# A change to a kernel

A Trainium2 kernel in raw Bass. Each change is traced through the code before it is run; then its result is given, and at the end why.

## The inputs

From the reference program:

~~~python
kernel_name = 'mk_seq_postln_d1_jaxref_r4_5884d6'
~~~

The reference program's inputs, by name, type and shape:

~~~text
L0_attn_x: float32 [4, 2048, 256]
L0_attn_W_in: float32 [256, 1024]
L0_attn_conv_w: float32 [512, 4]
L0_attn_conv_b: float32 [512]
L0_attn_W_x: float32 [512, 48]
L0_attn_W_dt: float32 [16, 512]
L0_attn_b_dt: float32 [512]
L0_attn_A_log: float32 [512, 16]
L0_attn_D: float32 [512]
L0_attn_W_out: float32 [512, 256]
L0_ffn_w_gate: int32 [768, 256]
L0_ffn_w_up: int32 [768, 256]
L0_ffn_w_down: int32 [256, 768]
~~~

## The kernel

This version passes the check below. Parts that the changes do not touch are left out, as marked.

~~~python
from contextlib import ExitStack
import numpy as np
import concourse.bass as bass
from concourse import mybir
F32 = mybir.dt.float32
F32R = mybir.dt.float32r
F16 = mybir.dt.float16
I32 = mybir.dt.int32
ALU = mybir.AluOpType
ACT = mybir.ActivationFunctionType
P = 128
T = 512
TT = T // P
KCONV = 4
HALO = KCONV - 1
LN_EPS = 1e-5
W_SCALE = 1.0 / 127.0
EXP_SET = "natural_log_exp_and_others"
SILU_SET = "silu_and_others"
FILL_AT = {"xin2": (2, 2), "xin3": (5, 7), "yt0": (6,), "yt1": (9,), "conv0": (10,), "o0": (10, 10, 13, 13),
           "o1": (13, 13, 14, 14), "conv1": (14,), "o2": (17, 17, 17, 18), "o3": (18, 18, 18, 18), "conv2": (19,),
           "res0": (20, 20), "res1": (23, 24), "x1t0": (26,), "conv3": (26,), "x1t1": (28,), "res2": (31, 31),
# ... lines 23 to 28 left out
FILLS = list(FILL_AT)
FRONT = ("xin", "conv", "res", "dtb", "ct", "dt")
BANK = {"xin2": 1, "xin3": 0, "yt0": 1, "yt1": 1, "conv0": 0, "o0": 1, "o1": 0, "conv1": 1, "o2": 1, "o3": 0,
        "conv2": 0, "res0": 1, "res1": 0, "x1t0": 1, "conv3": 0, "x1t1": 0, "res2": 1, "gate0": 0, "res3": 1,
        "gate1": 1, "gate2": 0, "gate3": 1, "gate4": 0, "gate5": 1, "up0": 1, "dtb": 0, "up1": 0, "up2": 1, "dt0": 0,
        "ct": 1, "up3": 1, "up4": 0, "dt1": 1, "up5": 0, "dt2": 1, "dt3": 0, "down0": 1, "xin0": 0, "down1": 1,
        "down2": 0, "down3": 1, "xin1": 0}
F_FILLS = sorted((name for name in FILLS if name.rstrip("0123456789") in FRONT), key=lambda name: FILL_AT[name][-1])
K_FILLS = sorted((name for name in FILLS if name not in F_FILLS), key=lambda name: FILL_AT[name][-1])
NK = len(K_FILLS)
K_AT = {name: n for n, name in enumerate(K_FILLS)}
FILL_BANKS = 2
EARLY_FILL = {"xin0": (0, 0), "xin1": (1, 3), "xin2": (5, 5), "xin3": (7, 7), "conv0": (4,), "conv1": (8,),
              "conv2": (14,), "conv3": (21,)}
EARLY_READ = {"xin0": 1, "xin1": 4, "xin2": 8, "xin3": 9, "conv0": 5.5, "conv1": 10, "conv2": 15, "conv3": 23}
UPPER = LOWER = 2
TURN_AT, WEIGH_AT, ADD_AT, BACK_AT = (4, 4, 6, 7), (5, 7), (5, 7), (7, 9)
GT = 4
READ_AT = {"xin0": -6.5, "conv0": 13.5, "res0": 25, "xin1": 2, "conv1": 16, "res1": 26, "xin2": 4.5, "conv2": 23,
           "res2": 32.5, "xin3": 9, "conv3": 28.5, "res3": 35, "dtb": 45, "ct": 47, "dt0": 48.5, "dt1": 50.5,
           "dt2": 52, "dt3": 54, "yt0": 8, "yt1": 10, "o0": 13.5, "o1": 14.5, "o2": 19, "o3": 19, "x1t0": 27.5,
           "x1t1": 29.5, "gate0": 36, "up0": 45.5, "gate1": 37, "up1": 45.5, "gate2": 38.5, "up2": 45.5,
           "gate3": 39.5, "up3": 48, "gate4": 40, "up4": 48, "gate5": 41, "up5": 50, "down0": 54, "down1": 59.5,
           "down2": 61.5, "down3": 63}
BEAT = {"soft exp": [48.5, 51, 56.5, 56.5], "soft ln": [49, 51.5, 57, 59.5], "add u": [52, 55, 60, 63],
        "times u": [53, 56, 63, 63], "x1 cut": [29, 35], "x1 low": [30.5, 31.5], "y upper": [5.5, 6.5],
        "times z": [8, 11, 13, 17], "mean": [21, 64], "rstd": [22, 79], "shift": [24, 90],
        "square": [(21, 21, 21, 21), (64, 65, 67, 76)], "norm": [(25, 26, 26, 26), (94, 100, 104, 104)],
        "halo": -23.5, "silu uz": [31, 32.5], "silu gate": [43.5, 45]}
FIRST_FILLS = ["xin0", "xin1", "xin2", "xin3", "conv2", "conv0", "conv1", "conv3", "dtb", "dt0", "dt1", "ct", "dt2", "dt3"]
FIRST_RES = ["o0", "o1", "o2", "o3"]
FIRST_CONVS = [2, 0, 1, 3]
DIAGONAL = FIRST_CONVS[0]
WARM = 20
CAST_AT, WEIGHT_PARTS = 13, 9
FIRST_AT = {name: n for n, name in enumerate(FIRST_FILLS)}
FIRST_BANKS = FILL_BANKS + 4
assert sorted(FIRST_FILLS + ["res0", "res1", "res2", "res3"]) == sorted(F_FILLS)
STORE_AT = max(int(BEAT["norm"][1][-1]) + 1 - 64, 0)
AHEAD = 2
DBU = 4
HOLD = (0, 3)
SILUS = sorted(int(BEAT[name][0]) for name in ("silu uz", "silu gate"))
assert all(start <= BEAT[name][1] <= int(start) + AHEAD + 0.5 for name in ("silu uz", "silu gate") for start in BEAT[name][:1])
assert not [at for kind in ("soft exp", "soft ln", "rstd") for at in BEAT[kind] for start, end in (BEAT["silu uz"], BEAT["silu gate"])
            if start < at % 64 <= end]
assert all(b - a > AHEAD + 1 for a, b in zip(SILUS, SILUS[1:]))
assert all(len(at) == TT and at[-1] <= BEAT["rstd"][n] for n, at in enumerate(BEAT["square"]))
AFTER_SILU = [start + AHEAD + 1 for start in SILUS]
HELD = {start + 1 + HOLD[n]: start + AHEAD for n, start in enumerate(SILUS) if HOLD[n]}
assert all(last < product < 64 and product - last <= DBU for product, last in HELD.items())
SLOTS = (0, 0.5)
def due(names, beat):
    return [name for name in names if READ_AT[name] == beat]
def fill_at(c, name):
    return EARLY_FILL[name] if c == 1 and name in EARLY_FILL else FILL_AT[name]
def read_at(c, name):
    return EARLY_READ[name] if c == 1 and name in EARLY_READ else READ_AT[name]
def halo_at(c):
    return max(BEAT["halo"], 0) if c == 1 else BEAT["halo"]
def fronts(i, beat, chunks):
    return [(c, beat + 64 * (i + 1 - c)) for c in (i + 1, i + 2) if c < chunks]
def state_due(at, i, beat):
    n, off = divmod(beat - at, 4)
    if off:
        return None
    return (i, n) if n >= 0 else (i - 1, n + 16)
def in_steps(at, beat, first, last):
    return not (first if beat < at else last)
def rows_due(kind, which, beat):
    return [t for t, at in enumerate(BEAT[kind][which]) if at == beat]
def tiles_due(kind, beat):
    return [n for n, at in enumerate(BEAT[kind]) if at == beat]
def mamba_swiglu(nc, x, x_t, w_in, conv_w, conv_b, w_x, w_dt, b_dt, a_log, d_skip, w_out, w_gate_t, w_up_t,
                 w_down_t, out):
    rows, DM = x.shape
    DI = w_out.shape[0]
    NS = a_log.shape[1]
    R = w_dt.shape[0]
    HID = w_down_t.shape[0]
    SEQ = 2048
    NCH = rows // T
    PER_SEQ = SEQ // T
    KK, DB, HB = DM // P, DI // P, HID // P
    NH = NS * DB
    NUP, NLOW = NS * UPPER, NS * LOWER
    NSUM = (NS - 1) * LOWER
    HALF = UPPER * P
    DP = DB // 2
    PIECE = 2
    NB = NS // PIECE
    SLIDE = PER_SEQ * NS // 2 - 1
# ... lines 121 to 123 left out
    XB, XC = 32, 64
    XD = P
    GROUP = P // KCONV
    GROUPS = P // GROUP
# ... lines 128 to 130 left out
    b_rows = nc.dram_tensor("b_rows", [2, NS, T], F32, kind="Internal").ap()
    with ExitStack() as ctx:
        def sb(name, shape, dt=F32):
            return ctx.enter_context(nc.sbuf_tensor(name, shape, dt))
        def bank(name):
            return ctx.enter_context(nc.psum_tensor(name, [P, T], F32))
        def sem(name):
            return ctx.enter_context(nc.semaphore(name))
# ... lines 139 to 156 left out
        z = sb("z", [P, 2, DB, T])
        delta = sb("delta", [P, 2, DB, T])
        du = sb("du", [P, 2, DB, T])
        xd = sb("xd", [XD, T])
        ct = sb("ct", [P, 2, TT, NS])
# ... lines 162 to 178 left out
        ht_upper, ht_lower = bank("ht_upper"), bank("ht_lower")
        y_upper = [bank(f"y_upper{n}") for n in range(2)]
        fill_banks = [bank(f"fill{n}") for n in range(FILL_BANKS)]
        win_loaded, res_loaded = sem("win_loaded"), sem("res_loaded")
        conv_loaded, w_loaded = sem("conv_loaded"), sem("w_loaded")
        small_loaded = sem("small_loaded")
        ones_set, wdt_zero = sem("ones_set"), sem("wdt_zero")
        ident_zero, ident_ready, tiles_set = sem("ident_zero"), sem("ident_ready"), sem("tiles_set")
        taps_ready, a_exp, a_ready, w_ready = sem("taps_ready"), sem("a_exp"), sem("a_ready"), sem("w_ready")
        da_ready, dbu_ready, h_ready = sem("da_ready"), sem("dbu_ready"), sem("h_ready")
        upper_turned, lower_turned = sem("upper_turned"), sem("lower_turned")
        gt_ready, gt_back, upper_done = sem("gt_ready"), sem("gt_back"), sem("upper_done")
        acc_begun, acc_done = sem("acc_begun"), sem("acc_done")
        first_loaded = [sem(f"first_loaded{m}") for m in range(DB)]
        direct_loaded, direct_ready = sem("direct_loaded"), sem("direct_ready")
        eye_ready, xs_loaded = sem("eye_ready"), sem("xs_loaded")
        xt_loaded, xin_ready = sem("xt_loaded"), sem("xin_ready")
        xin_filled, conv_filled, res_filled, dt_filled = [sem(f"{name}_filled") for name in ("xin", "conv", "res", "dt")]
        res_raw, conv_raw, u_ready, z_ready = sem("res_raw"), sem("conv_raw"), sem("u_ready"), sem("z_ready")
        first_res_ready, first_res_raw = sem("first_res_ready"), sem("first_res_raw")
        first_b_ready, rows_set = sem("first_b_ready"), sem("rows_set")
        xd_ready, ct_ready, dt_abs = sem("xd_ready"), sem("ct_ready"), sem("dt_abs")
        dt_exp, dt_ln = sem("dt_exp"), sem("dt_ln")
        relu_ready = sem("relu_ready")
        delta_ready, du_ready, b_written = sem("delta_ready"), sem("du_ready"), sem("b_written")
        b_loaded = [sem(f"b_loaded{n}") for n in range(2)]
        xr_loaded = [sem(f"xr_loaded{n}") for n in range(2)]
        kp_ready, diag_ready = sem("kp_ready"), sem("diag_ready")
        lower_done, res1_done = sem("lower_done"), sem("res1_done")
        upper_copied, lower_copied = sem("upper_copied"), sem("lower_copied")
        high_cut, high_ready, low_ready = sem("high_cut"), sem("high_ready"), sem("low_ready")
        gate_raw, gate_ready, hid_ready = sem("gate_raw"), sem("gate_ready"), sem("hid_ready")
        res2_done = sem("res2_done")
        mean_ready, sq_done = [[sem(f"{name}{n}") for n in range(2)] for name in ("mean_ready", "sq_done")]
        rstd_step, nmr_ready = [[sem(f"{name}{n}") for n in range(2)] for name in ("rstd_step", "nmr_ready")]
        tail_filled, y_tile = sem("tail_filled"), sem("y_tile")
        x1_ready = sem("x1_ready")
        o_ready, out_stored = sem("o_ready"), sem("out_stored")
        block = ctx.enter_context(nc.Block())
        def integers(n):
            flat = (kb[:, KK:KK + 3, :].rearrange("p n t -> p (n t)"), z[:, 1, :, :].rearrange("p m t -> p (m t)"))[n]
            return flat[:, 0:KK * HID].rearrange("p (k n) -> p k n", k=KK)
        def row_of_b(n):
            return acc[:, 0, n, 0:P]
        def high16(k):
            return kb[:, HB - KK + k, :].bitcast(F16)[:, 0:T]
        squares = kb[:, HB - 1, :].bitcast(mybir.dt.bfloat16).rearrange("p (t d) -> p t d", t=TT)
        def xt_place(c):
            return kb[:, 0:KK, :] if isinstance(c, int) and c == 1 else xt_s[:, :, :]
        def tap_rows(c, m, rows):
            if isinstance(c, int) and c == 0 and m:
                return h[rows, m // 2, :, 0:T]
            return xs[rows, :, :]
        def after(eng, semaphore, value):
            if not isinstance(value, int) or value > 0:
                eng.wait_ge(semaphore, value)
        def fill_bank(name):
            return fill_banks[BANK[name]]
        def front_bank(c, name):
            if isinstance(c, int) and c == 0:
                return (y_upper + fill_banks + [ht_upper, ht_lower])[FIRST_AT[name] % FIRST_BANKS]
            return fill_bank(name)
        def filled(c, name):
            kind = name.rstrip("0123456789")
            signal = {"xin": xin_filled, "conv": conv_filled, "res": res_filled}.get(kind, dt_filled)
            group = ("dtb", "ct", "dt") if signal is dt_filled else (kind,)
            order = [n for n in (FIRST_FILLS if c == 0 else F_FILLS) if n.rstrip("0123456789") in group]
            return signal, (c - (kind == "res")) * len(order) + order.index(name) + 1
        def ahead(beat):
            for start in SILUS:
                if start < beat <= start + AHEAD:
                    return beat - start - 1
            return None
        spare = da + fill_banks + [ht_upper, ht_lower] + y_upper
        DA0, DA1, FILL0, FILL1, HT0, HT1, TURN, YF = range(8)
        TAIL = {"y2": DA0, "y3": DA1, "o0": FILL1, "o1": HT0, "o2": HT1, "x0": YF, "o3": TURN,
                "g0 0": FILL1, "u0 0": HT0, "x1": DA0, "g0 1": HT1, "u0 1": TURN, "g0 2": DA1, "u0 2": FILL0,
                "g1 0": YF, "u1 0": DA0, "g1 1": FILL1, "u1 1": HT0, "g1 2": HT1, "u1 2": TURN,
                "d0": DA1, "d1": FILL0, "d2": YF, "d3": DA0}
        LAST, LPAR = NCH - 1, (NCH - 1) % 2
        HALFT = T // 2
        NPAIR = HB // 2
        def tail_bank(name):
            return spare[TAIL[name]]
        def wait_tail(eng, name):
            eng.wait_ge(tail_filled, list(TAIL).index(name) + 1)
        def tile(t):
            return slice(t * P, (t + 1) * P)
        def half_of(t):
            return slice(t * HALFT, (t + 1) * HALFT)
        def h_at(c, n):
            return SLIDE - (c % PER_SEQ * (NS // 2) + n // 2)
        def h_times(c, n, m, first, last):
            return h[:, n % 2, m, h_at(c, n) + first:h_at(c, n) + last]
        def h_end(c, n, m):
            return h_times(c, n, m, T - 1, T)
        def tail_high(t):
            return h[:, 0, t, HALFT:T].bitcast(F16).rearrange("p (k t) -> p k t", k=KK)
        def steps(step):
            for i in range(NCH):
                step(i, i % 2)
        @block.sync
        def _(sp):
            def load_xt(c):
                sp.dma_start(xt_place(c), xt_v[:, :, bass.ds(c * T, T)]).then_inc(xt_loaded, 16)
            def tokens(flat, start):
                return flat[bass.ds(start, T * DM)].rearrange("(t p d) -> p t d", p=P, t=TT)
            def load_x(c, par):
                sp.dma_start(xr[:, par, :, :], tokens(x_flat, c * (T * DM))).then_inc(xr_loaded[par], 16)
            def store(c, par):
                sp.wait_ge(o_ready, TT * (c + 1))
                sp.dma_start(tokens(out_flat, c * (T * DM)), xr[:, par, :, :]).then_inc(out_stored, 16)
            def shift_xin(c, m):
                if m == 0 or isinstance(c, int) and c == 0:
                    sp.wait_ge(xin_ready, c * (DB + 1) + (m + 2))
                else:
                    sp.wait_ge(*filled(c, f"conv{m - 1}"))
                for k in range(0, KCONV, 2 if isinstance(c, int) and c == 0 else 1):
                    sp.dma_start(tap_rows(c, m, slice(k, P, KCONV)), xin[:, m, k:k + T])\
                        .then_inc(first_loaded[m] if isinstance(c, int) and c == 0 else xs_loaded, 16)
            def write_b(c):
                for half in range(2):
                    after(sp, b_loaded[half], 8 * NB * (c - 1))
                after(sp, xd_ready, 2 * c + 2)
                sp.dma_start(b_rows[c % 2, :, :], xd[XB:XB + NS, :]).then_inc(b_written, 16)
            def spread_b(c, p, later=0):
                if p == 0:
                    after(sp, b_written, c * 16 + 16 * (later + 1))
                    if later:
                        after(sp, dbu_ready, (c * 8 + (NB - 1)) * (NH // 8))
                else:
                    after(sp, dbu_ready, c * NH + (later * NH + (p - 1) * PIECE * DB))
                sp.dma_start(brep[:, p % 2, :, :],
                             b_rows[(c + later) % 2, p * PIECE:(p + 1) * PIECE, :].partition_broadcast(P))\
                    .then_inc(b_loaded[p % 2], 16)
# ... lines 314 to 385 left out
        def _(pe):
            def taken(c, name):
                kind, n = name.rstrip("0123456789"), int(name[-1]) if name[-1].isdigit() else 0
                return {"xin": (xin_ready, c * (DB + 1) + n + 2), "conv": (conv_raw, c * DB + n + 1),
                        "res": (res_raw, (c - 1) * DB + n + 1), "dtb": (xd_ready, 2 * c + 2), "ct": (ct_ready, c + 1),
                        "dt": (dt_abs, c * DB + n + 1), "yt": (lower_copied, c * DP + n + 1),
                        "o": (res1_done, c * TT + n + 1), "x1t": (low_ready, c * KK + n + 1),
                        "gate": (gate_raw, c * HB + n + 1), "up": (hid_ready, c * HB + n + 1),
                        "down": (res2_done, (c + 1) * TT + n + 1), "first": (first_res_raw, n + 1)}[kind]
# ... lines 395 to 409 left out
            def wait_bank(c, name):
                if (c, name) in held_before and held_before[c, name]:
                    pe.wait_ge(*taken(*held_before[c, name]))
                elif (c, name) in held_before:
                    wait_first([n for n in FIRST_FILLS if front_bank(0, n) is front_bank(c, name)][-1])
                elif FIRST_AT[name] >= FIRST_BANKS:
                    wait_first(FIRST_FILLS[FIRST_AT[name] - FIRST_BANKS])
            def wait_first(held):
                signal, count = taken(0, held)
                pe.wait_ge(signal, FIRST_CONVS.index(int(held[-1])) + 1 if held[:4] == "conv" else count)
            def in_proj(c, name, m, k):
                if k == 0:
                    pe.wait_ge(xt_loaded, 16 * (c + 1))
                    wait_bank(c, name)
                mm = nc.tensor.matmul(front_bank(c, name)[:, :], win_s[:, k, m * P:(m + 1) * P], xt_place(c)[:, k, :],
                                      start=(k == 0), stop=(k == KK - 1))
                if k == KK - 1:
                    mm.then_inc(filled(c, name)[0], 1)
            def conv(c, name, m):
                if isinstance(c, int) and c == 0:
                    pe.wait_ge(first_loaded[m], 16 * KCONV)
                else:
                    if m + 1 < DB:
                        pe.wait_ge(xin_ready, c * (DB + 1) + (m + 3))
                    pe.wait_ge(xs_loaded, 16 * KCONV * DB * (c - 1) + 16 * KCONV * (m + 1))
                wait_bank(c, name)
                for g in range(GROUPS):
                    mm = nc.tensor.matmul(front_bank(c, name)[g * GROUP:(g + 1) * GROUP, :], taps[:, m, g, :],
                                          tap_rows(c, m, slice(0, P))[:, g, :], start=True, stop=True)
                mm.then_inc(conv_filled, 1)
            def direct_conv():
                wait_bank(0, f"conv{DIAGONAL}")
                pe.wait_ge(direct_ready, KCONV)
                pe.wait_ge(xin_ready, DIAGONAL + 2)
                for k in range(KCONV):
                    mm = nc.tensor.matmul(front_bank(0, f"conv{DIAGONAL}")[:, :], direct_d[:, k, :], xin[:, DIAGONAL, k:k + T],
                                          start=(k == 0), stop=(k == KCONV - 1))
                mm.then_inc(conv_filled, 1)
# ... lines 448 to 459 left out
            def turn_c(c):
                pe.wait_ge(xd_ready, 2 * c + 2)
                wait_bank(c, "ct")
                for t in range(TT):
                    mm = nc.tensor.transpose(front_bank(c, "ct")[:, t * NS:(t + 1) * NS],
                                             xd[XC:XC + NS, t * P:(t + 1) * P], ident[XC:XC + NS, XC:XC + NS])
                mm.then_inc(dt_filled, 1)
            def dt_proj(c, name, m):
                pe.wait_ge(xd_ready, 2 * c + 2)
                wait_bank(c, name)
                nc.tensor.matmul(front_bank(c, name)[:, :], wdt_s[:, m * P:(m + 1) * P], xd[:, :],
                                 start=True, stop=True).then_inc(dt_filled, 1)
            def turn_sum(c, name, par, pair):
                wait_bank(c, name)
                for k in range(2):
                    skip(fill_bank(name), par, 2 * pair + k, slice(HALF, T), k == 0)
                pe.wait_ge(acc_done, (c + 1) * NSUM)
                for k in range(2):
                    for t in range(LOWER):
                        m = 2 * pair + k
                        mm = turn_onto(fill_bank(name)[:, k * HALF + t * P:k * HALF + (t + 1) * P],
                                       acc[:, par, t, m * P:(m + 1) * P], k == 1 and t == LOWER - 1)
                mm.then_inc(kp_ready, 1)
            def turn_onto(dst, block, last):
                return nc.tensor.matmul(dst, lhsT=block, rhs=ident[:, :], is_transpose=True, start=False, stop=last,
                                        skip_group_check=True)
            def skip(bank, par, m, times, begins):
                nc.tensor.matmul(bank[:, m % 2 * HALF:(m % 2 + 1) * HALF], diag_d[:, m, :], u[:, par, m, times],
                                 start=begins, stop=False, skip_group_check=True)
            def out_proj(c, name, t, m):
                pe.wait_ge(upper_done if t < UPPER else lower_done, c * DP + m // 2 + 1)
                if m == 0:
                    wait_bank(c, name)
                mm = nc.tensor.matmul(fill_bank(name)[:, 0:DM], kb[:, m, t * P:(t + 1) * P], wout_s[:, m, :],
                                      start=(m == 0), stop=(m == DB - 1))
                if m == DB - 1:
                    mm.then_inc(kp_ready, 1)
            def turn_x1(c, name, par, k):
                wait_bank(c, name)
                for t in range(TT):
                    pe.wait_ge(x1_ready, c * TT + t + 1)
                    mm = nc.tensor.transpose(fill_bank(name)[:, t * P:(t + 1) * P],
                                             xr[:, par, t, k * P:(k + 1) * P], ident[:, :])
                mm.then_inc(kp_ready, 1)
            def hidden(c, name, w, n, k):
                if k == 0:
                    wait_bank(c, name)
                if n == 0:
                    pe.wait_ge(high_ready, c * KK + k + 1)
                    pe.wait_ge(low_ready, c * KK + k + 1)
                for half in range(2):
                    mm = nc.tensor.matmul(fill_bank(name)[:, :], w[:, k, n * P:(n + 1) * P], x1t[:, half, k, :],
                                          start=(k == 0 and half == 0), stop=(k == KK - 1 and half == 1))
                if k == KK - 1:
                    mm.then_inc(kp_ready, 1)
            def down(c, name, t, n):
                if t == 0:
                    pe.wait_ge(hid_ready, c * HB + n + 1)
                if n == 0:
                    wait_bank(c, name)
                mm = nc.tensor.matmul(fill_bank(name)[:, 0:DM], kb[:, n, t * P:(t + 1) * P], wd_s[:, n, :],
                                      start=(n == 0), stop=(n == HB - 1))
                if n == HB - 1:
                    mm.then_inc(kp_ready, 1)
            def first_res(name, m, k):
                if k == 0:
                    wait_bank(0, f"first{m}")
                mm = nc.tensor.matmul(fill_bank(name)[:, :], win_s[:, k, (DB + m) * P:(DB + m + 1) * P],
                                      xt_place(0)[:, k, :], start=(k == 0), stop=(k == KK - 1))
                if k == KK - 1:
                    mm.then_inc(first_res_ready, 1)
# ... lines 531 to 573 left out
            def turn(bank, i, n, t):
                for m in range(DB):
                    mm = nc.tensor.transpose(bank[:, m * P:(m + 1) * P], h_times(i, n, m, t * P, (t + 1) * P), ident[:, :])
                return mm
            def turn_upper(i, n, k):
                pe.wait_ge(h_ready, i * NH + (n + 1) * DB)
                after(pe, gt_ready, i * NUP + n * UPPER + k)
                turn(ht_upper, i, n, k).then_inc(upper_turned, 1)
            def turn_lower(i, n, k):
                pe.wait_ge(h_ready, i * NH + (n + 1) * DB)
                before = n * LOWER + k - 1
                if 0 <= before < LOWER:
                    pe.wait_ge(acc_begun, i * LOWER + before + 1)
                else:
                    after(pe, acc_done, i * NSUM + max(before - LOWER + 1, 0))
                turn(ht_lower, i, n, UPPER + k).then_inc(lower_turned, 1)
# ... lines 590 to 614 left out
            def first_b(n):
                nc.tensor.matmul(da[n][:, :], row_of_b(n), xd[:, :],
                                 start=True, stop=True).then_inc(first_b_ready, 1)
# ... lines 618 to 644 left out
            pe.wait_ge(xd_ready, 2)
            pe.wait_ge(delta_ready, 1)
            pe.wait_ge(res_loaded, 16)
            def step(i, par):
                first, last = [isinstance(i, int) and i == c for c in (0, NCH - 1)]
                if isinstance(i, int) and i == 1:
                    pe.wait_ge(w_loaded, 16 * 4)
                    pe.wait_ge(w_ready, WEIGHT_PARTS)
                for beat in range(NH):
                    turns(i, par, beat, first, False)
                    fill(i, beat)
            steps(step)
            def tail_skip(name, k):
                for m in range(DB):
                    nc.tensor.matmul(tail_bank(name)[:, tile(m)], diag_d[:, m, :], u[:, LPAR, m, tile(UPPER + k)],
                                     start=(m == 0), stop=False, skip_group_check=True)
# ... lines 661 to 666 left out
            def tail_turn_y(name, k):
                pe.wait_ge(acc_done, NCH * NSUM - (LOWER - 1 - k))
                for m in range(DB):
                    mm = turn_onto(tail_bank(name)[:, tile(m)], acc[:, LPAR, k, tile(m)], m == DB - 1)
                mm.then_inc(tail_filled, 1)
            def tail_out(name, t):
                pe.wait_ge(y_tile, t + 1)
                for m in range(DB):
                    mm = nc.tensor.matmul(tail_bank(name)[:, 0:DM], kb[:, m, tile(t)], wout_s[:, m, :],
                                          start=(m == 0), stop=(m == DB - 1))
                mm.then_inc(tail_filled, 1)
            def tail_turn_x1(name, half):
                pe.wait_ge(x1_ready, LAST * TT + 2 * half + 2)
                for k in range(KK):
                    for t in range(2):
                        mm = nc.tensor.transpose(tail_bank(name)[:, tile(2 * k + t)],
                                                 xr[:, LPAR, 2 * half + t, tile(k)], ident[:, :])
                mm.then_inc(tail_filled, 1)
            def tail_hidden(name, w, half, pair):
                pe.wait_ge(high_ready, LAST * KK + half + 1)
                pe.wait_ge(low_ready, LAST * KK + half + 1)
                for j in range(2):
                    for k in range(KK):
                        for part in range(2):
                            mm = nc.tensor.matmul(tail_bank(name)[:, half_of(j)], w[:, k, tile(2 * pair + j)],
                                                  x1t[:, part, k, half_of(half)], start=(k == 0 and part == 0),
                                                  stop=(k == KK - 1 and part == 1))
                mm.then_inc(tail_filled, 1)
            def tail_down(name, t):
                pe.wait_ge(hid_ready, LAST * HB + NPAIR * (t // 2 + 1))
                for n in range(HB):
                    mm = nc.tensor.matmul(tail_bank(name)[:, 0:DM], kb[:, n, tile(t)], wd_s[:, n, :],
                                          start=(n == 0), stop=(n == HB - 1))
                mm.then_inc(tail_filled, 1)
            pe.wait_ge(h_ready, NCH * NH)
            pe.wait_ge(res2_done, NCH * TT)
            for name in TAIL:
# ... lines 704 to 719 left out
                elif n == 0:
                    pe.wait_ge(res1_done, LAST * TT + min(2 + pair * 2, TT))
                    tail_hidden(name, wg_s if kind == "g" else wu_s, n, pair)
                else:
                    if pair:
                        pe.wait_ge(gate_raw, LAST * HB + pair)
                        pe.wait_ge(hid_ready, LAST * HB + pair)
                    tail_hidden(name, wg_s if kind == "g" else wu_s, n, pair)
        @block.scalar
        def _(act):
            def copy(dst, src):
                return nc.scalar.activation(dst, src, ACT.Copy)
            def front(c, par, beat):
                if beat == halo_at(c):
                    start = T + (HALO if c % PER_SEQ == 0 else 0)
                    after(act, xin_ready, c * (DB + 1))
                    copy(xin[:, :, 0:HALO], xin[:, :, start:start + HALO]).then_inc(xin_ready, 1)
                read_front(c, par, [name for name in F_FILLS if read_at(c, name) == beat])
                for m in tiles_due("soft exp", beat):
                    soft_exp(c, par, m)
                for m in tiles_due("soft ln", beat):
                    soft_ln(c, par, m)
            def read_front(c, par, names):
                for name in names:
# ... lines 744 to 766 left out
                    else:
                        if c:
                            nc.scalar.activation(du[:, par, m, :], b[:, :], ACT.Relu).then_inc(relu_ready, 1)
                        nc.scalar.activation(delta[:, par, m, :], b[:, :], ACT.Abs).then_inc(dt_abs, 1)
                        if not c:
                            soft_exp(c, par, m)
                            soft_ln(c, par, m)
            def soft_exp(c, par, m):
                act.wait_ge(dt_abs, c * DB + m + 1)
                nc.scalar.activation(delta[:, par, m, :], delta[:, par, m, :], ACT.Exp, scale=-1.0).then_inc(dt_exp, 1)
            def soft_ln(c, par, m):
                act.wait_ge(dt_exp, c * DB + m + 1)
                nc.scalar.activation(delta[:, par, m, :], delta[:, par, m, :], ACT.Ln, bias=1.0).then_inc(dt_ln, 1)
            def silu_u(c, par):
                act.wait_ge(conv_raw, (c + 1) * DB)
                nc.scalar.activation(u[:, par, :, :], u[:, par, :, :], ACT.Silu).then_inc(u_ready, 1)
            def silu_z(c, par):
                act.wait_ge(res_raw, c * DB)
                nc.scalar.activation(z[:, par, :, :], z[:, par, :, :], ACT.Silu).then_inc(z_ready, 1)
            def silu_g(c, half):
                blocks = slice(half * HB // 2, (half + 1) * HB // 2)
                act.wait_ge(gate_raw, c * HB + (half + 1) * HB // 2)
                nc.scalar.activation(kb[:, blocks, :], kb[:, blocks, :], ACT.Silu).then_inc(gate_ready, 1)
            def minus_mean(c, which):
                act.wait_ge((res1_done, res2_done)[which], (c + which + 1) * TT)
                after(act, nmr_ready[which], c)
                nc.scalar.activation(neg_mean[:, which, :], row_sum[:, which, :], ACT.Copy, scale=-1.0 / DM)\
                    .then_inc(mean_ready[which], 1)
            def square(c, par, which, t):
                act.wait_ge(mean_ready[which], c + 1)
                nc.scalar.activation(squares[:, t, :], xr[:, par, t, :], ACT.Square, bias=neg_mean[:, which, t:t + 1],
                                     accum_out=sq[:, which, t:t + 1]).then_inc(sq_done[which], 1)
            def reciprocal_std(c, which):
                after(act, (x1_ready, o_ready)[which], TT * c)
                act.wait_ge(sq_done[which], TT * (c + 1))
                nc.scalar.activation(rstd[:, which, :], sq[:, which, :], ACT.Ln, bias=eps_s[:, 0:1], scale=1.0 / DM)\
                    .then_inc(rstd_step[which], 1)
                act.wait_ge(rstd_step[which], 2 * c + 1)
                nc.scalar.activation(rstd[:, which, :], rstd[:, which, :], ACT.Exp, scale=-0.5).then_inc(rstd_step[which], 1)
            def copy_y(pair, times, y):
                return copy(kb[:, 2 * pair:2 * pair + 2, times], y.rearrange("p (m t) -> p m t", m=2))
            def back(c, par, beat):
                for pair in tiles_due("y upper", beat):
                    act.wait_ge(res2_done, TT * (c + 1))
                    act.wait_ge(gt_back, (c + 1) * NUP)
                    copy_y(pair, slice(0, HALF), y_upper[pair]).then_inc(upper_copied, 1)
                for name in due(K_FILLS, beat):
                    n = int(name[-1])
                    b = fill_bank(name)
                    if name[:2] == "yt":
                        act.wait_ge(kp_ready, c * NK + K_AT[name] + 1)
                        copy_y(n, slice(HALF, T), b).then_inc(lower_copied, 1)
                    elif name[:3] == "x1t":
                        act.wait_ge(kp_ready, c * NK + K_AT[name] + 1)
                        copy(high16(n), b[:, :]).then_inc(high_cut, 1)
                    elif name[:4] == "gate":
                        act.wait_ge(kp_ready, c * NK + K_AT[name] + 1)
                        nc.scalar.activation(kb[:, n, :], b[:, :], ACT.Copy, scale=W_SCALE)\
                            .then_inc(gate_raw, 1)
                for k in tiles_due("x1 cut", beat):
                    act.wait_ge(high_cut, c * KK + k + 1)
                    copy(x1t[:, 0, k, :], high16(k)).then_inc(high_ready, 1)
                norms(c, par, beat)
            def tail_std(which, t):
                after(act, (x1_ready, o_ready)[which], LAST * TT)
                act.wait_ge(mean_ready[which], LAST + t + 1)
                nc.scalar.activation(h[:, which, t, 0:DM], xr[:, LPAR, t, :], ACT.Square, bias=neg_mean[:, which, t:t + 1],
                                     accum_out=sq[:, which, t:t + 1]).then_inc(sq_done[which], 1)
                act.wait_ge(sq_done[which], TT * LAST + t + 1)
                nc.scalar.activation(rstd[:, which, t:t + 1], sq[:, which, t:t + 1], ACT.Ln, bias=eps_s[:, 0:1],
                                     scale=1.0 / DM).then_inc(rstd_step[which], 1)
                act.wait_ge(rstd_step[which], 2 * (LAST + t) + 1)
                nc.scalar.activation(rstd[:, which, t:t + 1], rstd[:, which, t:t + 1], ACT.Exp, scale=-0.5)\
                    .then_inc(rstd_step[which], 1)
            def tail_cut(half):
                wait_tail(act, f"x{half}")
                copy(tail_high(half), tail_bank(f"x{half}").rearrange("p (k t) -> p k t", k=KK)).then_inc(high_cut, 1)
                act.wait_ge(high_cut, LAST * KK + half + 1)
                copy(x1t[:, 0, :, half_of(half)], tail_high(half)).then_inc(high_ready, 1)
            def tail_gate(half, pair):
                name = f"g{half} {pair}"
                wait_tail(act, name)
                nc.scalar.activation(kb[:, 2 * pair:2 * pair + 2, half_of(half)],
                                     tail_bank(name).rearrange("p (n t) -> p n t", n=2), ACT.Silu, scale=W_SCALE)\
                    .then_inc(gate_raw, 1)
            def norms(c, par, beat):
                for which in tiles_due("mean", beat):
                    minus_mean(c, which)
                for which in range(2):
                    for t in rows_due("square", which, beat):
                        square(c, par, which, t)
                for which in tiles_due("rstd", beat):
                    reciprocal_std(c, which)
            def exp(i, par, beat):
                n, m = beat // DB, beat % DB
                if n == 0:
                    act.wait_ge(delta_ready, i * DB + m + 1)
                slot = ahead(beat)
                if slot is None:
                    dst, used = da[beat % 2], beat - 2
                    while ahead(used) is not None:
                        used -= 2
                else:
                    dst = da_ahead[:, slot, :]
                    window = SILUS.index(beat - slot - 1)
                    used = (SILUS[window - 1] - (0 if window else NH)) + 1 + slot
                after(act, h_ready, i * NH + used + 1)
                nc.scalar.activation(dst[:, :], delta[:, par, m, :], ACT.Exp, scale=a_s[:, m, n:n + 1])\
                    .then_inc(da_ready, 1)
            def weigh(i, par, n, k):
                if n == 0:
                    act.wait_ge(ct_ready, i + 1)
                act.wait_ge(upper_turned, i * NUP + n * UPPER + k + 1)
                after(act, gt_back, i * NUP + n * UPPER + k + 1 - GT)
                nc.scalar.activation(gt[:, (n * UPPER + k) % GT, :], ht_upper[:, :], ACT.Copy, scale=ct[:, par, k, n:n + 1])\
                    .then_inc(gt_ready, 1)
            def begin_sum(i, par, k):
                act.wait_ge(ct_ready, i + 1)
                act.wait_ge(lower_turned, i * NLOW + k + 1)
                nc.scalar.activation(acc[:, par, k, :], ht_lower[:, :], ACT.Copy, scale=ct[:, par, UPPER + k, 0:1])\
                    .then_inc(acc_begun, 1)
            def sums(i, par, beat, first, last):
                for k in range(2):
                    due_now = state_due(WEIGH_AT[k], i, beat)
                    if due_now is not None and in_steps(WEIGH_AT[k], beat, first, last):
                        c, n = due_now
                        weigh(c, par if beat >= WEIGH_AT[k] else 1 - par, n, k)
                    if beat == ADD_AT[k] and not last:
                        begin_sum(i, par, k)
            for g in range(GROUPS):
                act.dma_start(direct_w[slice(g, P, GROUPS), :],
                              conv_w.rearrange("(j k) n -> n j k", k=KCONV)[DIAGONAL * GROUPS + g],
                              allow_slow_non_contiguous=True).then_inc(direct_loaded, 16)
# ... lines 900 to 904 left out
            for m in FIRST_CONVS[1:]:
                act.wait_ge(xin_ready, m + 2)
                for k in range(1, KCONV, 2):
                    act.dma_start(tap_rows(0, m, slice(k, P, KCONV)), xin[:, m, k:k + T]).then_inc(first_loaded[m], 16)
            for m in FIRST_CONVS:
                act.wait_ge(*filled(0, f"conv{m}"))
# ... lines 911 to 917 left out
            act.wait_ge(b_loaded[0], 16)
            exp(0, 0, 0)
            read_front(0, 0, ["dt2"])
            exp(0, 0, 1)
            read_front(0, 0, ["dt3"])
            def between(i, par, at):
# ... lines 924 to 935 left out
                beat = int(at)
                if at in (BEAT["silu uz"][0], BEAT["silu gate"][0]):
                    for b in range(beat + 1, beat + 1 + AHEAD):
                        exp(i, par, b)
# ... lines 940 to 953 left out
            def step(i, par):
                first = i == 0
                for beat in range(NH):
                    if ahead(beat) is None and beat not in AFTER_SILU and not (first and beat < 2):
                        exp(i, par, beat)
                    for slot in SLOTS:
                        if slot:
                            sums(i, par, beat, first, False)
                        between(i, par, beat + slot)
# ... lines 963 to 977 left out
            tail_gate(0, 2)
            for pair in range(NPAIR):
                tail_gate(1, pair)
            nc.scalar.preload_act_table_set(EXP_SET)
            for t in range(TT):
                tail_std(1, t)
        @block.gpsimd
        def _(pool):
            nc.gpsimd.memset(ident[:, :], 0.0).then_inc(ident_zero, 1)
            pool.wait_ge(ident_zero, 1)
            nc.gpsimd.affine_select(out=ident[:, :], in_=ident[:, :], compare_op=ALU.not_equal, fill=1.0, base=0,
                                    pattern=[[-1, P]], channel_multiplier=1).then_inc(ident_ready, 1)
            pool.wait_ge(ident_ready, 1)
            pool.wait_ge(small_loaded, 16 * 7)
            for m in range(DB):
                nc.gpsimd.tensor_scalar(diag_d[:, m, :], ident[:, :], d_s[:, m:m + 1], None, ALU.mult).then_inc(diag_ready, 1)
            def times_b(i, par, beat):
                n, m = beat // DB, beat % DB
                if n == 0:
                    pool.wait_ge(du_ready, i * DB + m + 1)
                if n % PIECE == 0 and m == 0:
                    piece = n // PIECE
                    pool.wait_ge(b_loaded[piece % 2], 8 * NB * i + 16 * (piece // 2 + 1))
                used = beat - DBU if beat >= DBU else max(b for b in range(NH) if b % DBU == beat) - NH
                after(pool, h_ready, i * NH + max(used, HELD.get(beat, used)) + 1)
                nc.gpsimd.tensor_tensor(dbu[:, beat % DBU, :], du[:, par, m, :],
                                        brep[:, n // PIECE % 2, n % PIECE, :], ALU.mult).then_inc(dbu_ready, 1)
            def cast(n, k):
                if n == 0 and k == 0:
                    pool.wait_ge(w_loaded, 16 * 4)
                if n < 2:
                    third = slice(k * (HID // 3), (k + 1) * (HID // 3))
                    nc.gpsimd.tensor_copy((wg_s, wu_s)[n][:, :, third], integers(n)[:, :, third].bitcast(I32))\
                        .then_inc(w_ready, 1)
                else:
                    third = slice(2 * k, 2 * k + 2)
                    nc.gpsimd.tensor_scalar(wd_s[:, third, :], wd_s[:, third, :].bitcast(I32), W_SCALE, None, ALU.mult)\
                        .then_inc(w_ready, 1)
            def shift(c, which):
                pool.wait_ge(mean_ready[which], c + 1)
                pool.wait_ge(rstd_step[which], 2 * (c + 1))
                nc.gpsimd.tensor_tensor(nmr[:, which, :], neg_mean[:, which, :], rstd[:, which, :], ALU.mult)\
                    .then_inc(nmr_ready[which], 1)
            def normalise(c, par, which, t):
                pool.wait_ge(nmr_ready[which], c + 1)
                nc.gpsimd.tensor_scalar(xr[:, par, t, :], xr[:, par, t, :], rstd[:, which, t:t + 1],
                                        nmr[:, which, t:t + 1], ALU.mult, ALU.add)\
                    .then_inc((x1_ready, o_ready)[which], 1)
            def positive_part(c, par, m):
                pool.wait_ge(relu_ready, (c - 1) * DB + m + 1)
                pool.wait_ge(dt_ln, c * DB + m + 1)
                nc.gpsimd.tensor_tensor(delta[:, par, m, :], delta[:, par, m, :], du[:, par, m, :], ALU.add)\
                    .then_inc(delta_ready, 1)
            def times_u(c, par, m):
                pool.wait_ge(u_ready, c)
                pool.wait_ge(delta_ready, c * DB + m + 1)
                nc.gpsimd.tensor_tensor(du[:, par, m, :], delta[:, par, m, :], u[:, par, m, :], ALU.mult)\
                    .then_inc(du_ready, 1)
            def times_z(c, par, k):
                if k < DP:
                    pool.wait_ge(z_ready, c + 1)
                    pool.wait_ge(upper_copied, c * DP + k + 1)
                else:
                    pool.wait_ge(lower_copied, c * DP + k - DP + 1)
                blocks, times = slice(k % DP * 2, k % DP * 2 + 2), slice(0, HALF) if k < DP else slice(HALF, T)
                nc.gpsimd.tensor_tensor(kb[:, blocks, times], kb[:, blocks, times], z[:, par, blocks, times], ALU.mult)\
                    .then_inc(upper_done if k < DP else lower_done, 1)
            def step(i, par):
                first, last = [isinstance(i, int) and i == c for c in (0, NCH - 1)]
                for beat in range(NH):
                    times_b(i, par, beat)
                    if first and CAST_AT <= beat < CAST_AT + 2 * WEIGHT_PARTS and (beat - CAST_AT) % 2 == 0:
                        cast(*divmod((beat - CAST_AT) // 2, 3))
                    for which in [] if first else tiles_due("shift", beat):
                        shift(i - 1, which)
                    for which in [] if isinstance(i, int) and i < 2 else tiles_due("shift", NH + beat):
                        shift(i - 2, which)
                    for which in range(2):
                        for t in [] if first else rows_due("norm", which, beat):
                            normalise(i - 1, 1 - par, which, t)
                        for t in [] if isinstance(i, int) and i < 2 else rows_due("norm", which, NH + beat):
                            normalise(i - 2, par, which, t)
                    for k in [] if first else tiles_due("times z", beat):
                        times_z(i - 1, 1 - par, k)
                    for m in [] if last else tiles_due("add u", beat):
                        positive_part(i + 1, 1 - par, m)
                    for m in [] if last else tiles_due("times u", beat):
                        times_u(i + 1, 1 - par, m)
            steps(step)
# ... lines 1067 to 1073 left out
        def _(dve):
            def residual(c, par, name, which):
                n, t = K_AT[name], int(name[-1])
                dve.wait_ge(kp_ready, c * NK + n + 1)
                nc.vector.scalar_tensor_tensor(out=xr[:, par, t, :], in0=fill_bank(name)[:, 0:DM], scalar=1.0,
                                               in1=xr[:, par, t, :], op0=ALU.mult, op1=ALU.add,
                                               accum_out=row_sum[:, which, t:t + 1])\
                    .then_inc((res1_done, res2_done)[which], 1)
            def back(c, par, beat):
                for name in due(K_FILLS, beat):
# ... lines 1084 to 1094 left out
                    elif name[:4] == "down":
                        residual(c, par, name, 1)
                for k in tiles_due("x1 low", beat):
                    dve.wait_ge(high_cut, c * KK + k + 1)
                    nc.vector.tensor_tensor(x1t[:, 1, k, :], fill_bank(f"x1t{k}")[:, :], high16(k), ALU.subtract)\
# ... lines 1100 to 1130 left out
            def tail_norm(which, t):
                dve.wait_ge(mean_ready[which], LAST + t + 1)
                dve.wait_ge(rstd_step[which], 2 * (LAST + t + 1))
                nc.vector.tensor_scalar(xr[:, LPAR, t, :], xr[:, LPAR, t, :], neg_mean[:, which, t:t + 1],
                                        rstd[:, which, t:t + 1], ALU.add, ALU.mult)\
                    .then_inc((x1_ready, o_ready)[which], 1)
            def tail_low(half):
                dve.wait_ge(high_cut, LAST * KK + half + 1)
                nc.vector.tensor_tensor(x1t[:, 1, :, half_of(half)],
                                        tail_bank(f"x{half}").rearrange("p (k t) -> p k t", k=KK), tail_high(half),
                                        ALU.subtract).then_inc(low_ready, 1)
            def tail_hid(half, pair):
                name = f"u{half} {pair}"
                hid = kb[:, 2 * pair:2 * pair + 2, half_of(half)]
                dve.wait_ge(gate_raw, LAST * HB + half * NPAIR + pair + 1)
                wait_tail(dve, name)
                nc.vector.scalar_tensor_tensor(out=hid, in0=tail_bank(name).rearrange("p (n t) -> p n t", n=2),
                                               scalar=W_SCALE, in1=hid, op0=ALU.mult, op1=ALU.mult)\
                    .then_inc(hid_ready, 1)
            def scan(i, beat):
# ... lines 1151 to 1158 left out
                nc.vector.tensor_tensor_scan(h_times(i, n, m, 0, T), da[beat % 2][:, :] if slot is None
                                             else da_ahead[:, slot, :], dbu[:, beat % DBU, :],
                                             0.0 if begins else h_end(i - 1, n, m),
                                             ALU.mult, ALU.add).then_inc(h_ready, 1)
            def sum_states(i, par, n, k):
                if n == 0:
                    return
                dve.wait_ge(lower_turned, i * NLOW + n * LOWER + k + 1)
                if n == 1:
                    dve.wait_ge(acc_begun, i * LOWER + k + 1)
                else:
                    dve.wait_ge(acc_done, i * NSUM + (n - 2) * LOWER + k + 1)
                nc.vector.scalar_tensor_tensor(out=acc[:, par, k, :], in0=ht_lower[:, :],
                                               scalar=ct[:, par, UPPER + k, n:n + 1], in1=acc[:, par, k, :],
                                               op0=ALU.mult, op1=ALU.add).then_inc(acc_done, 1)
            def sums(i, par, beat, first, last):
                for k in range(2):
                    due_now = state_due(ADD_AT[k], i, beat)
                    if due_now is not None and in_steps(ADD_AT[k], beat, first, last):
                        c, n = due_now
                        sum_states(c, par if beat >= ADD_AT[k] else 1 - par, n, k)
# ... lines 1180 to 1196 left out
            nc.vector.tensor_reduce(eye[:, :], ident[:, :].rearrange("p (j k) -> p j k", k=KCONV), mybir.AxisListType.X,
                                    ALU.add).then_inc(eye_ready, 1)
            dve.wait_ge(eye_ready, 1)
            for m in range(DB):
# ... lines 1201 to 1203 left out
            def first_xin(m):
                name = f"xin{m}"
                dve.wait_ge(*filled(0, name))
                dve.wait_ge(xin_ready, m + 1)
                nc.vector.tensor_copy(xin[:, m, HALO:HALO + T], front_bank(0, name)[:, :]).then_inc(xin_ready, 1)
# ... lines 1209 to 1218 left out
            def first_u(m):
                d = delta[:, 0, m, :]
                dve.wait_ge(dt_ln, m + 1)
                nc.vector.scalar_tensor_tensor(out=d, in0=front_bank(0, f"dt{m}")[:, :], scalar=0.0, in1=d,
                                               op0=ALU.max, op1=ALU.add).then_inc(delta_ready, 1)
                dve.wait_ge(delta_ready, m + 1)
                dve.wait_ge(conv_raw, FIRST_CONVS.index(m) + 1)
                nc.vector.tensor_tensor(du[:, 0, m, :], d, u[:, 0, m, :], ALU.mult).then_inc(du_ready, 1)
            dve.wait_ge(a_exp, 1)
            nc.vector.tensor_scalar(a_s[:, :, :], a_s[:, :, :], -1.0, None, ALU.mult).then_inc(a_ready, 1)
# ... lines 1229 to 1233 left out
            def step(i, par):
                first = isinstance(i, int) and i == 0
                for beat in range(NH):
                    if first and beat + 1 < DB:
                        first_u(beat + 1)
                    scan(i, beat)
                    for slot in SLOTS:
                        if slot:
                            sums(i, par, beat, first, False)
                        if not first:
                            back(i - 1, 1 - par, beat + slot)
# ... lines 1245 to 1274 left out
def groups_apart(w):
    xin, res = w[:, :w.shape[1] // 2], w[:, w.shape[1] // 2:]
    xin = xin.reshape(w.shape[0], -1, KCONV, P // KCONV).swapaxes(2, 3).reshape(xin.shape)
    return np.concatenate([xin, res], axis=1)
def taps_first(w):
    group = P // KCONV
    return w.reshape(-1, group, KCONV).transpose(1, 2, 0).reshape(P, -1)
def kernel(L0_attn_x, L0_attn_W_in, L0_attn_conv_w, L0_attn_conv_b, L0_attn_W_x, L0_attn_W_dt, L0_attn_b_dt,
# ... lines 1283 to 1300 left out
    args = [nc.dram_tensor(name, a.shape, mb.dt.from_np(a.dtype), kind="ExternalInput").ap()
            for name, a in arrays.items()]
    out = nc.dram_tensor("out", rows.shape, mb.dt.from_np(rows.dtype), kind="ExternalOutput").ap()
# ... lines 1304 to 1307 left out
~~~

## The check

Each version is built for the chip and then run in the instruction-level simulator with its race detector on. The run must end, and the outputs must be finite and agree with the reference within bounds. A version can fail by a data race, a semaphore race, a deadlock, NaN or inf, wrong values, a read of memory that it has not written, or a refusal by the build. The simulator fills memory that was never written with NaN and refuses most reads of bytes that still belong to an earlier tile.

## Change 1, to the kernel above

~~~diff
--- before.py
+++ after.py
@@ -50,8 +50,8 @@
            "x1t1": 29.5, "gate0": 36, "up0": 45.5, "gate1": 37, "up1": 45.5, "gate2": 38.5, "up2": 45.5,
            "gate3": 39.5, "up3": 48, "gate4": 40, "up4": 48, "gate5": 41, "up5": 50, "down0": 54, "down1": 59.5,
            "down2": 61.5, "down3": 63}
-BEAT = {"soft exp": [48.5, 51, 56.5, 56.5], "soft ln": [49, 51.5, 57, 59.5], "add u": [52, 55, 60, 63],
-        "times u": [53, 56, 63, 63], "x1 cut": [29, 35], "x1 low": [30.5, 31.5], "y upper": [5.5, 6.5],
+BEAT = {"soft exp": [48.5, 51, 55.5, 56], "soft ln": [49, 51.5, 57, 58.5], "add u": [52, 55, 58, 60],
+        "times u": [55, 58, 62, 63], "x1 cut": [29, 35], "x1 low": [30.5, 31.5], "y upper": [5.5, 6.5],
         "times z": [8, 11, 13, 17], "mean": [21, 64], "rstd": [22, 79], "shift": [24, 90],
         "square": [(21, 21, 21, 21), (64, 65, 67, 76)], "norm": [(25, 26, 26, 26), (94, 100, 104, 104)],
         "halo": -23.5, "silu uz": [31, 32.5], "silu gate": [43.5, 45]}
@@ -200,6 +200,7 @@
         xd_ready, ct_ready, dt_abs = sem("xd_ready"), sem("ct_ready"), sem("dt_abs")
         dt_exp, dt_ln = sem("dt_exp"), sem("dt_ln")
         relu_ready = sem("relu_ready")
+        delta_added = [sem(f"delta_added{m}") for m in range(DB)]
         delta_ready, du_ready, b_written = sem("delta_ready"), sem("du_ready"), sem("b_written")
         b_loaded = [sem(f"b_loaded{n}") for n in range(2)]
         xr_loaded = [sem(f"xr_loaded{n}") for n in range(2)]
@@ -859,8 +860,10 @@
                     reciprocal_std(c, which)
             def exp(i, par, beat):
                 n, m = beat // DB, beat % DB
-                if n == 0:
-                    act.wait_ge(delta_ready, i * DB + m + 1)
+                if n == 0 and i:
+                    act.wait_ge(delta_added[m], 16 * i)
+                elif n == 0:
+                    act.wait_ge(delta_ready, m + 1)
                 slot = ahead(beat)
                 if slot is None:
                     dst, used = da[beat % 2], beat - 2
@@ -1026,11 +1029,10 @@
             def positive_part(c, par, m):
                 pool.wait_ge(relu_ready, (c - 1) * DB + m + 1)
                 pool.wait_ge(dt_ln, c * DB + m + 1)
-                nc.gpsimd.tensor_tensor(delta[:, par, m, :], delta[:, par, m, :], du[:, par, m, :], ALU.add)\
-                    .then_inc(delta_ready, 1)
+                pool.dma_start(delta[:, par, m, :], du[:, par, m, :], accum_op=ALU.add).then_inc(delta_added[m], 16)
             def times_u(c, par, m):
                 pool.wait_ge(u_ready, c)
-                pool.wait_ge(delta_ready, c * DB + m + 1)
+                pool.wait_ge(delta_added[m], 16 * c)
                 nc.gpsimd.tensor_tensor(du[:, par, m, :], delta[:, par, m, :], u[:, par, m, :], ALU.mult)\
                     .then_inc(du_ready, 1)
             def times_z(c, par, k):
~~~

### Trace

1. The diff, hunk by hunk.
 - `BEAT`: "soft exp" becomes [48.5, 51, 55.5, 56], "soft ln" [49, 51.5, 57, 58.5], "add u" [52, 55, 58, 60] and "times u" [55, 58, 62, 63]. This touches ACT and Pool program order only.
 - Semaphores: a new list `delta_added[m]`, one per block m, four in all.
 - `exp`: at n == 0 with i > 0 it waits on `delta_added[m]` at 16*i; chunk 0 keeps `delta_ready` at m + 1.
 - `positive_part`: the Pool add into `delta` becomes an accumulating DMA from `du`, adding 16 to `delta_added[m]`.
 - `times_u`: its wait becomes `delta_added[m]` at 16*c.

2. Beats against the asserts. The SILU windows are (31, 32.5] and (43.5, 45]. The new soft beats run from 48.5 to 58.5, so none falls inside. The ACT slots are 0 and 0.5, so 55.5 and 58.5 are visited. The Pool beats are integers. Every changed beat is reached exactly once per step.

3. Order inside ACT. `READ_AT` gives dt0 48.5, dt1 50.5, dt2 52 and dt3 54. In `front`, `read_front` comes first, then exps, then lns. Block 0: Abs 48.5, Exp 48.5, Ln 49. Block 1: 50.5, 51, 51.5. Block 2: 52, 55.5, 57. Block 3: 54, 56, 58.5. `soft_exp` waits for `dt_abs` at c*DB + m + 1, and `soft_ln` for `dt_exp` at the same count. The exps still run in order m = 0..3, and so do the lns, so a cumulative count names the right block. The Exp and Ln share `EXP_SET`, and no Silu lies between beats 45 and 64.

4. Is the accumulating DMA legal? Source `du[:, par, m, :]` and destination `delta[:, par, m, :]` are both [128, 512] F32 by `sb`'s default dtype, with no cast. The Trainium skill's DMA page makes per-element accumulation SWDGE-only, issued from GpSimd, and this one is issued on `pool`. Both operands are SBUF, the partition is dim 0, a run is 2048 bytes, and no destination element is named twice. The increment is 16. Legality closes.

5. Are the DMA's inputs complete at issue? `positive_part` keeps both waits: `relu_ready` at (c - 1)*DB + m + 1 and `dt_ln` at c*DB + m + 1. For c = 1, m = 0 these are 1 and 5; for c = 1, m = 3, 4 and 8. Relu is issued only `if c`, so its count starts with chunk 1. `dt_ln` for chunk 0 gives 4 increments. Both waits sit on the issuing queue before the DMA, so Ln's write to delta and Relu's write to du have finished.

6. Does anything touch delta or du while the DMA is in flight? The same DMA page warns that an accumulate reads its destination and writes it later, so any other access to those bytes must wait for its semaphore. Two successors are printed. `times_u` reads delta and overwrites du, the DMA's source; it first waits for `delta_added[m]` at 16*c, so both RAW on delta and WAR on du close. `exp` reads `delta[:, par, m, :]` in beats m = 0..3 of step i behind 16*i; later n on ACT follow that wait in queue order. Each block's wait covers its own slice.

7. Are the counts right? For c = 1 one DMA per m brings `delta_added[m]` from 0 to 16, and both waits ask 16. For c = 2 the wait asks 32, and for c = NCH - 1 it asks 16*(NCH - 1). `positive_part(i + 1)` is skipped only when `last`, so chunks 1 to NCH - 1 each get one. Chunk 0 has none, and `exp` with i == 0 uses `delta_ready`, which `first_u` raises to 4. Correct.

8. Could two DMAs fill one semaphore together? The DMA page warns about two in flight on one count. Block m of chunk c + 1 is issued a full step after that of chunk c, and Pool's `times_u` has waited for the earlier one in between. Different blocks use different semaphores, so overlapping DMAs do not mix counts. ACT's wait for 16*i also precedes the next increment: Pool reaches beat 52 of step i only after `h_ready` counts that depend on ACT's exps of that step. No semaphore race.

9. Who else waited on `delta_ready`? It now stops at 4. Printed waits are `pe.wait_ge(delta_ready, 1)`, `first_u`'s own m + 1 ≤ 4, and `exp` for chunk 0. All are met. Parts of `read_front`, `between` and the tail are left out, and no printed line asks for more than 4.

10. Reuse of the parity buffers two chunks later. Relu overwrites `du[par]` and Abs overwrites `delta[par]` for c + 2 around beat 48 of step c + 1. By then ACT has waited for all four `delta_added` of chunk c. `times_u(c)` has raised `du_ready`, `times_b` waits for it, its `dbu_ready` feeds `scan`, and ACT waits on `h_ready` in step c + 1 past all beats of step c. The chain covers the DMA's read and write.

11. Deadlock? Pool at beat 58 runs `times_b(58)`, then waits for Ln of block 2, which ACT issues at 57. ACT before that needs exp(57), which asks scan 55; scan 55 needs dbu 55, already issued. At beat 60 Pool needs Ln of block 3 at 58.5; ACT needs exp(58), hence scan 56 and dbu 56, again before Pool's stall. "norm" and "times z" of the older chunk fall at beats up to 40 of a step, so nothing there hangs behind beat 58. `times_u` at 55, 58, 62 and 63 waits for DMAs issued at 52, 55, 58 and 60 on the same queue; nothing follows in a circle.

12. `du_ready` order. `times_u` issues m = 0, 1, 2, 3 at 55, 58, 62, 63, so `times_b`'s count i*DB + m + 1 still names block m. With `last` nothing is issued. `times_u` for m = 0 also needs `u_ready` at c, from the Silu at 31 or 32.5 of the same step, earlier on ACT.

13. Values. The sum is still Ln term plus Relu term in fp32, added once; no new rounding appears. No SBUF or PSUM is added, and four semaphores are small beside the 256 on the core, of which some are reserved.

14. Weighing. The riskiest access is `times_u` overwriting `du` while the DMA may still read it, closed by `pool.wait_ge(delta_added[m], 16 * c)`. The remaining doubt is a wait on `delta_ready` in unseen lines, which nothing printed supports. The forecast is a pass.

Verdict before the run: it passes the check (chance of passing: 85 in 100).

### Result

The version passed the check. It also gave the right result on a Trainium2 chip.

## Why change 1 passed

A near version deadlocked:

~~~text
DeadlockException: Deadlock detected!
simulate(): machine quiescent with 13 timeline(s) still parked — deadlock:
  Core 0: PL waits for an instruction of its own.
  Core 0: PL is stuck at I-19991 (TensorTensor, kernel.py:1039): delta_added0 (Sem152) is 0 and must be >= 16. PL I-19998 (DMACopy, kernel.py:1034) would add 16, but comes 4 instructions after this wait, on the same engine; 14 more instructions would add to it.
  Core 0: SP is stuck at I-126 (DMACopy, kernel.py:312): dbu_ready (Sem115) is 54 and must be >= 56. PL I-19993 (TensorTensor, kernel.py:1006) would add 1, but comes 1 instruction after I-19991, where PL is stuck; 969 more instructions would add to it.
  Core
~~~

From that version to this one:

~~~diff
--- before.py
+++ after.py
@@ -51,6 +51,6 @@
            "gate3": 39.5, "up3": 48, "gate4": 40, "up4": 48, "gate5": 41, "up5": 50, "down0": 54, "down1": 59.5,
            "down2": 61.5, "down3": 63}
-BEAT = {"soft exp": [48.5, 51, 56.5, 56.5], "soft ln": [49, 51.5, 57, 59.5], "add u": [52, 55, 60, 63],
-        "times u": [53, 56, 63, 63], "x1 cut": [29, 35], "x1 low": [30.5, 31.5], "y upper": [5.5, 6.5],
+BEAT = {"soft exp": [48.5, 51, 55.5, 56], "soft ln": [49, 51.5, 57, 58.5], "add u": [52, 55, 58, 60],
+        "times u": [55, 58, 62, 63], "x1 cut": [29, 35], "x1 low": [30.5, 31.5], "y upper": [5.5, 6.5],
         "times z": [8, 11, 13, 17], "mean": [21, 64], "rstd": [22, 79], "shift": [24, 90],
         "square": [(21, 21, 21, 21), (64, 65, 67, 76)], "norm": [(25, 26, 26, 26), (94, 100, 104, 104)],
@@ -201,5 +201,5 @@
         dt_exp, dt_ln = sem("dt_exp"), sem("dt_ln")
         relu_ready = sem("relu_ready")
-        delta_added = [sem(f"delta_added{n}") for n in range(2)]
+        delta_added = [sem(f"delta_added{m}") for m in range(DB)]
         delta_ready, du_ready, b_written = sem("delta_ready"), sem("du_ready"), sem("b_written")
         b_loaded = [sem(f"b_loaded{n}") for n in range(2)]
@@ -862,5 +862,5 @@
                 n, m = beat // DB, beat % DB
                 if n == 0 and i:
-                    act.wait_ge(delta_added[m // 2], 16 * i)
+                    act.wait_ge(delta_added[m], 16 * i)
                 elif n == 0:
                     act.wait_ge(delta_ready, m + 1)
@@ -1030,11 +1030,8 @@
                 pool.wait_ge(relu_ready, (c - 1) * DB + m + 1)
                 pool.wait_ge(dt_ln, c * DB + m + 1)
-                if m % 2:
-                    pair = slice(m - 1, m + 1)
-                    pool.dma_start(delta[:, par, pair, :], du[:, par, pair, :], accum_op=ALU.add)\
-                        .then_inc(delta_added[m // 2], 16)
+                pool.dma_start(delta[:, par, m, :], du[:, par, m, :], accum_op=ALU.add).then_inc(delta_added[m], 16)
             def times_u(c, par, m):
                 pool.wait_ge(u_ready, c)
-                pool.wait_ge(delta_added[m // 2], 16 * c)
+                pool.wait_ge(delta_added[m], 16 * c)
                 nc.gpsimd.tensor_tensor(du[:, par, m, :], delta[:, par, m, :], u[:, par, m, :], ALU.mult)\
                     .then_inc(du_ready, 1)
~~~

The easiest place to break was Pool's own program order. `times_u` waits on Pool for a count that only a DMA issued from Pool can add, so `positive_part` for that block must come earlier on that queue. Here each m issues its own `pool.dma_start(delta[:, par, m, :], du[:, par, m, :], accum_op=ALU.add)` at beats 52, 55, 58, 60, and `times_u` follows at 55, 58, 62, 63; at beat 55 the two serve different blocks. The wait `pool.wait_ge(delta_added[m], 16 * c)` is therefore always behind its increment, and it also keeps `times_u` from overwriting `du` while the DMA reads it.

The near version issued a DMA only `if m % 2`, so blocks 0 and 1 were added at m = 1, beat 55, while "times u" for m = 0 stood at 53 and waited on `delta_added[m // 2]`. The message says so: PL is stuck at I-19991 with `delta_added0` 0 and 16 needed, and I-19998 "comes 4 instructions after this wait, on the same engine". SP's wait on `dbu_ready` (54 of 56) only follows from it, since I-19993 stands behind I-19991. The rule comes from the message and the code: a queue cannot pass a wait whose increment it issues later.

The trace in hindsight. The forecast was right. Step 11 decided the deadlock question by placing the DMAs at 52, 55, 58 and 60 before the matching waits; steps 6 and 7 closed the overwrite of du and the counts. Step 11's «"norm" and "times z" of the older chunk fall at beats up to 40 of a step» is right: 104 − 64 = 40. Step 2's "none falls inside" holds for (31, 32.5] and (43.5, 45]. Step 10's "around beat 48" is loose: Abs and Relu of dt0 to dt3 run at 48.5 to 54, which leaves the chain intact. Step 9 rested partly on left-out lines; the pass settles that no unseen wait asks more of `delta_ready`.

To carry over. When a compute step on Pool becomes a DMA issued from the same queue, check for every block that the issue stands before the first wait for its count on that queue, above all where one DMA serves two blocks.
